# Reworked kernel start-up: finer-grained first loads on two queues, warm-up matmuls, and a reordered prologue on the PE, Vector and Pool engines

A Trainium2 kernel in raw Bass, reviewed for correctness before it was run.

## The reference

~~~python
import numpy as np
import jax
import jax.numpy as jnp
def _softmax(x, axis=-1):
    return jax.nn.softmax(x, axis=axis)
def _gelu(x):
    return jax.nn.gelu(x, approximate=True)
def _silu(x):
    return jax.nn.silu(x)
def _sigmoid(x):
    return jax.nn.sigmoid(x)
def _layernorm(x, axis=-1, eps=1e-05):
    m = jnp.mean(x, axis=axis, keepdims=True)
    v = jnp.var(x, axis=axis, keepdims=True)
    return (x - m) / jnp.sqrt(v + eps)
def _scatter_add(tgt, idx, src, axis=0):
    return tgt.at[idx].add(src)
def _segment_sum(src, seg, n):
    return jax.ops.segment_sum(src, seg, n)
kernel_name = 'mk_flamingo_gated_d1_seqx_r4_573a83'
def setup_inputs(seed: int=0):
    np.random.seed(seed)
    _w = jnp.asarray
    def _rec_inputs():
        import jax
        import jax.numpy as jnp
        _rk = jax.random.key(seed)
        x = -0.0002928 + 1 * jax.random.normal(jax.random.fold_in(_rk, 1), (16, 128, 256), jnp.float32)
        _lenS = 128 - jax.random.randint(jax.random.fold_in(_rk, 7), (16,), 0, max(1, 128 // 4) + 1, jnp.int32)
        _lenS2 = 128 - jax.random.randint(jax.random.fold_in(_rk, 8), (16,), 0, max(1, 128 // 4) + 1, jnp.int32)
        _ctx_1024P = jax.random.normal(jax.random.fold_in(_rk, 11), (16, 16, 256), jnp.float32)
        _ctx_1024c = jax.random.dirichlet(jax.random.fold_in(_rk, 511), 0.3 * jnp.ones((16,), jnp.float32), (16, 128))
        _ctx_1024t = jnp.einsum('bsk,bkd->bsd', _ctx_1024c, _ctx_1024P)
        _ctx_1024t = _ctx_1024t * jax.lax.rsqrt(jnp.mean(jnp.square(_ctx_1024t)) + 1e-12) * 0.953939
        ctx_1024 = -1.39393e-06 + 0.999914 * (_ctx_1024t + 0.3 * jax.random.normal(jax.random.fold_in(_rk, 611), (16, 128, 256), jnp.float32))
        _g = jax.random.normal(jax.random.fold_in(_rk, 9001), (2, 1), jnp.float32)
        _g = jnp.sign(_g) * jnp.maximum(jnp.abs(_g), 1.0) + (_g == 0) * 1.0
        g_xattn = _g[0]
        g_ffn = _g[1]
        return (x, ctx_1024, g_xattn, g_ffn)
    x, ctx_1024, g_xattn, g_ffn = _rec_inputs()
    def _L0_xattn_setup():
        import jax, jax.numpy as jnp
        import numpy as np
        D_MODEL = 256
        NHEAD = 16
        D_HEAD = D_MODEL // NHEAD
        B, L = (2, 512)
        key = jax.random.key(seed)
        ks = jax.random.split(key, 11)
        s = 1.0 / np.sqrt(D_MODEL)
        return {'Q': jax.random.normal(ks[0], (B, L, D_MODEL), jnp.float32), 'K': jax.random.normal(ks[1], (B, L, D_MODEL), jnp.float32), 'V': jax.random.normal(ks[2], (B, L, D_MODEL), jnp.float32), 'Wq': jax.random.normal(ks[3], (D_MODEL, D_MODEL), jnp.float32) * s, 'bq': jax.random.normal(ks[4], (D_MODEL,), jnp.float32) * 0.01, 'Wk': jax.random.normal(ks[5], (D_MODEL, D_MODEL), jnp.float32) * s, 'bk': jax.random.normal(ks[6], (D_MODEL,), jnp.float32) * 0.01, 'Wv': jax.random.normal(ks[7], (D_MODEL, D_MODEL), jnp.float32) * s, 'bv': jax.random.normal(ks[8], (D_MODEL,), jnp.float32) * 0.01, 'Wo': jax.random.normal(ks[9], (D_MODEL, D_MODEL), jnp.float32) * s, 'bo': jax.random.normal(ks[10], (D_MODEL,), jnp.float32) * 0.01}
    _L0_xattn_all = _L0_xattn_setup()
    _L0_xattn_in = {k: v for k, v in _L0_xattn_all.items() if k in ('Wq', 'bq', 'Wk', 'bk', 'Wv', 'bv', 'Wo', 'bo')}
    del _L0_xattn_all
    def _L0_ffn_setup():
        import jax, jax.numpy as jnp
        import numpy as np
        B, T, D = (2, 256, 256)
        E = 16
        H = 512
        K = 2
        HS = H * 2
        key = jax.random.key(seed)
        ks = jax.random.split(key, 16)
        s = 0.02
        f32 = jnp.float32
        return {'x': jax.random.normal(ks[0], (B, T, D), f32), 'Wg': jax.random.normal(ks[1], (D, E), f32) * s, 'W1': jax.random.normal(ks[2], (E, D, H), f32) * s, 'b1': jax.random.normal(ks[3], (E, H), f32) * s, 'W11': jax.random.normal(ks[4], (E, D, H), f32) * s, 'b11': jax.random.normal(ks[5], (E, H), f32) * s, 'W2': jax.random.normal(ks[6], (E, H, D), f32) * s, 'b2': jax.random.normal(ks[7], (E, D), f32) * s, 'Ws1': jax.random.normal(ks[8], (D, HS), f32) * s, 'bs1': jax.random.normal(ks[9], (HS,), f32) * s, 'Ws11': jax.random.normal(ks[10], (D, HS), f32) * s, 'bs11': jax.random.normal(ks[11], (HS,), f32) * s, 'Ws2': jax.random.normal(ks[12], (HS, D), f32) * s, 'bs2': jax.random.normal(ks[13], (D,), f32) * s}
    _L0_ffn_all = _L0_ffn_setup()
    _L0_ffn_in = {k: v for k, v in _L0_ffn_all.items() if k in ('Wg', 'W1', 'b1', 'W11', 'b11', 'W2', 'b2', 'Ws1', 'bs1', 'Ws11', 'bs11', 'Ws2', 'bs2')}
    del _L0_ffn_all
    return {'x': x, 'ctx_1024': ctx_1024, 'g_xattn': g_xattn, 'g_ffn': g_ffn, 'L0_xattn_Wq': _L0_xattn_in['Wq'], 'L0_xattn_bq': _L0_xattn_in['bq'], 'L0_xattn_Wk': _L0_xattn_in['Wk'], 'L0_xattn_bk': _L0_xattn_in['bk'], 'L0_xattn_Wv': _L0_xattn_in['Wv'], 'L0_xattn_bv': _L0_xattn_in['bv'], 'L0_xattn_Wo': _L0_xattn_in['Wo'], 'L0_xattn_bo': _L0_xattn_in['bo'], 'L0_ffn_Wg': _L0_ffn_in['Wg'], 'L0_ffn_W1': _L0_ffn_in['W1'], 'L0_ffn_b1': _L0_ffn_in['b1'], 'L0_ffn_W11': _L0_ffn_in['W11'], 'L0_ffn_b11': _L0_ffn_in['b11'], 'L0_ffn_W2': _L0_ffn_in['W2'], 'L0_ffn_b2': _L0_ffn_in['b2'], 'L0_ffn_Ws1': _L0_ffn_in['Ws1'], 'L0_ffn_bs1': _L0_ffn_in['bs1'], 'L0_ffn_Ws11': _L0_ffn_in['Ws11'], 'L0_ffn_bs11': _L0_ffn_in['bs11'], 'L0_ffn_Ws2': _L0_ffn_in['Ws2'], 'L0_ffn_bs2': _L0_ffn_in['bs2']}
def reference(x, ctx_1024, g_xattn, g_ffn, L0_xattn_Wq, L0_xattn_bq, L0_xattn_Wk, L0_xattn_bk, L0_xattn_Wv, L0_xattn_bv, L0_xattn_Wo, L0_xattn_bo, L0_ffn_Wg, L0_ffn_W1, L0_ffn_b1, L0_ffn_W11, L0_ffn_b11, L0_ffn_W2, L0_ffn_b2, L0_ffn_Ws1, L0_ffn_bs1, L0_ffn_Ws11, L0_ffn_bs11, L0_ffn_Ws2, L0_ffn_bs2):
    import jax
    import jax.numpy as jnp
    def _L0_xattn_ref(Q, K, V, Wq, bq, Wk, bk, Wv, bv, Wo, bo):
        import jax, jax.numpy as jnp
        import numpy as np
        D_MODEL = 256
        NHEAD = 16
        D_HEAD = D_MODEL // NHEAD
        B, L = (2, 512)
        b, l, _ = Q.shape
        q = (Q @ Wq.T + bq).reshape(b, l, NHEAD, D_HEAD)
        k = (K @ Wk.T + bk).reshape(b, l, NHEAD, D_HEAD)
        v = (V @ Wv.T + bv).reshape(b, l, NHEAD, D_HEAD)
        scale = jnp.asarray(1.0 / np.sqrt(D_HEAD), q.dtype)
        scores = jnp.einsum('bqhd,bkhd->bhqk', q, k) * scale
        attn = jax.nn.softmax(scores, axis=-1)
        out = jnp.einsum('bhqk,bkhd->bqhd', attn, v)
        out = out.reshape(b, l, D_MODEL)
        return out @ Wo.T + bo
    def _L0_ffn_ref(x, Wg, W1, b1, W11, b11, W2, b2, Ws1, bs1, Ws11, bs11, Ws2, bs2):
        import jax, jax.numpy as jnp
        import numpy as np
        B, T, D = (2, 256, 256)
        E = 16
        H = 512
        K = 2
        HS = H * 2
        b, t, d = x.shape
        xf = x.reshape(b * t, d)
        n = xf.shape[0]
        logits = xf @ Wg
        _, topi = jax.lax.top_k(logits, K)
        mask = jnp.zeros((n, E), bool).at[jnp.arange(n)[:, None], topi].set(True)
        gates = jax.nn.softmax(jnp.where(mask, logits, -jnp.inf), axis=-1)
        y = jnp.zeros_like(xf)
        for e in range(E):
            h = jax.nn.silu(xf @ W1[e] + b1[e]) * (xf @ W11[e] + b11[e])
            y = y + (h @ W2[e] + b2[e]) * gates[:, e, None]
        z = jax.nn.silu(xf @ Ws1 + bs1) * (xf @ Ws11 + bs11) @ Ws2 + bs2
        return (y + z).reshape(b, t, d)
    x = x + jnp.tanh(g_xattn[0]) * _L0_xattn_ref(_layernorm(x, axis=-1), ctx_1024, ctx_1024, L0_xattn_Wq, L0_xattn_bq, L0_xattn_Wk, L0_xattn_bk, L0_xattn_Wv, L0_xattn_bv, L0_xattn_Wo, L0_xattn_bo)
    x = x + jnp.tanh(g_ffn[0]) * _L0_ffn_ref(_layernorm(x, axis=-1), L0_ffn_Wg, L0_ffn_W1, L0_ffn_b1, L0_ffn_W11, L0_ffn_b11, L0_ffn_W2, L0_ffn_b2, L0_ffn_Ws1, L0_ffn_bs1, L0_ffn_Ws11, L0_ffn_bs11, L0_ffn_Ws2, L0_ffn_bs2)
    return x
_drawn_inputs = setup_inputs
def setup_inputs(seed=0):
    import zlib
    import numpy as np
    out = dict(_drawn_inputs(seed))
    spreads = {}
    factors = {'L0_xattn_bq': 8.0,
     'L0_xattn_bk': 64.0,
     'L0_xattn_bv': 8.0,
     'L0_xattn_bo': 7.651,
     'L0_ffn_Wg': 3.183,
     'L0_ffn_W1': 3.88,
     'L0_ffn_b1': 8.0,
     'L0_ffn_W11': 3.843,
     'L0_ffn_b11': 8.0,
     'L0_ffn_W2': 3.826,
     'L0_ffn_b2': 4.583,
     'L0_ffn_bs1': 39.689,
     'L0_ffn_bs11': 39.864,
     'L0_ffn_bs2': 3.114}
    for name, (base, spread) in spreads.items():
        noise = np.random.default_rng([zlib.crc32(name.encode()), seed]).standard_normal(out[name].shape)
        drawn = base * np.exp(spread * noise) if base else spread * noise
        out[name] = jnp.asarray(drawn.astype(out[name].dtype))
    for name, factor in factors.items():
        out[name] = (out[name] * factor).astype(out[name].dtype)
    return out
~~~

## The kernel before

This version passed the check below.

Parts that the change does not touch are left out, as marked.

~~~python
from contextlib import ExitStack
import concourse.bass as bass
from concourse import mybir
P = 128
F32 = mybir.dt.float32
F32R = mybir.dt.float32r
I32 = mybir.dt.int32
U32 = mybir.dt.uint32
ALU = mybir.AluOpType
ACT = mybir.ActivationFunctionType
AX = mybir.AxisListType
TILES = 16
D = 256
DC = D // P
CTX = 128
NH = 16
DH = D // NH
HG = P // DH
RT = 2
RH = HG // RT
CW = 2 * DH
E = 16
HID = 512
HC = HID // P
SHID = 1024
SC = SHID // P
HALVES = SHID // HID
EPS = 1e-5
SCALE = DH ** -0.5
PAIRS = TILES // 2
UNITS = 4
TOKENS = TILES * P
TOPK = 2
BLOCKS = (TOPK * TOKENS + E * (P - 1)) // P
ROWS = BLOCKS * P
XBUFS = 4
AHEAD = 6
LOOPED = (BLOCKS - 1 - AHEAD) // 4 * 4
ITEMS = E + 2
USLOTS = 2
WSLOTS = 3
UCOLS = 2 * DC * HID
DCOLS = HC * D
BCOLS = 2 * HID + D
ZROWS = WSLOTS * DCOLS // D
ZDMAS = -(-BLOCKS // ZROWS)
GROUP = 4
PIECES = 2 * (PAIRS - 4)
GATHERS = 8
NEXT_PIECES = 4
PAD = TILES // 2
EARLY = 2 * (PAIRS - 1)
C_ID, C_TRI, C_ONE, C_HM = 0, P, 2 * P, 3 * P
C_IE = C_HM + HG
C_IB = C_IE + E
C_IT = C_IB + BLOCKS
CONSTS = C_IT + TILES
B_Q, B_K, B_V, B_S1, B_S11 = 0, DC, 2 * DC, 3 * DC, 3 * DC + SC
BIASES = 3 * DC + 2 * SC
def flamingo_layer(nc, x, ctx_t, attn_w, col_bias, bo, g_xattn, g_ffn, w_gate, up_w, down_w, expert_bias,
                   bs2, consts, out):
    es = ExitStack()
    with es:
        def sb(name, shape, dt=F32):
            return es.enter_context(nc.sbuf_tensor(name, shape, dt))
        def sem(name):
            return es.enter_context(nc.semaphore(name))
        sorted_x = nc.dram_tensor("sorted_x", (ROWS, D), F32, kind="Internal").ap()
        sorted_y = nc.dram_tensor("sorted_y", (ROWS, D), F32, kind="Internal").ap()
        big = es.enter_context(nc.psum_tensor("big", [P, 2, 2, 512], F32))
        mid = es.enter_context(nc.psum_tensor("mid", [P, 2, 512], F32))
        work = es.enter_context(nc.psum_tensor("work", [P, 512], F32))
        last = es.enter_context(nc.psum_tensor("last", [P, 512], F32))
        zbank = (last, work)
        const = sb("const", [P, CONSTS])
        ident = const[:, C_ID:C_ID + P]
        bias = sb("bias", [P, BIASES])
        tanh_g = sb("tanh_g", [P, 2])
        gates_in = sb("gates_in", [P, 2])
        x_all = sb("x_all", [P, TILES, D])
        xf_all = sb("xf_all", [P, TILES, D])
        xfT_hi = sb("xfT_hi", [P, DC, TOKENS], F32R)
# ... lines 83 to 85 left out
        u_lo = sb("u_lo", [P, USLOTS, UCOLS], F32R)
        dring = sb("dring", [P, WSLOTS, DCOLS])
        bring = sb("bring", [P, WSLOTS, BCOLS])
        xsT_hi = sb("xsT_hi", [P, 2, D], F32R)
# ... lines 90 to 107 left out
        ARENA = 16128
# ... lines 109 to 116 left out
        pT = part(2 * 4 * P).rearrange("p (g h q) -> p g h q", g=2, h=4)
        wqkvo = part(4 * DC * D).rearrange("p (w c n) -> p w c n", w=4, c=DC)
        vpad = part(2 * UNITS * HG * CW).rearrange("p (s u h c) -> p s u h c", s=2, u=UNITS, h=HG)
        xn = part(2 * D).rearrange("p (b n) -> p b n", b=2)
        xnT = part(DC * 2 * P).rearrange("p (c n) -> p c n", c=DC)
        ctxT = part(DC * 2 * CTX).rearrange("p (c n) -> p c n", c=DC)
        ctxT_1 = part(DC * 2 * CTX).rearrange("p (c n) -> p c n", c=DC)
        qT = part(DC * 2 * P).rearrange("p (c n) -> p c n", c=DC)
# ... lines 125 to 130 left out
        sil = part(2 * 512).rearrange("p (s n) -> p s n", s=2)
        rt = part(4 * TILES * E).rearrange("p (i n) -> p i n", i=4)
        blk_cmp = part(BLOCKS * E).rearrange("p (b e) -> p b e", e=E)
        taken[0] -= (4 * TILES + BLOCKS) * E
        blocks_at = taken[0]
        hb1 = part(2 * HID).rearrange("p (s n) -> p s n", s=2)
        hb11 = part(2 * HID).rearrange("p (s n) -> p s n", s=2)
        gg = part(2 * HID).rearrange("p (s n) -> p s n", s=2)
        gT = part(2 * HID).rearrange("p (s c n) -> p s c n", s=2, c=HC)
        xs = part(XBUFS * D).rearrange("p (s n) -> p s n", s=XBUFS)
        ysb = part(2 * D).rearrange("p (s n) -> p s n", s=2)
        raw = part(2 * UCOLS).rearrange("p (s n) -> p s n", s=2)
        gs_hi = u_hi[:, 0, 0:2 * 512].rearrange("p (s n) -> p s n", s=2)
        gs_lo = u_lo[:, 0, 0:2 * 512].rearrange("p (s n) -> p s n", s=2)
        d_hi, d_lo = u_hi[:, 0, 2 * 512:UCOLS], u_lo[:, 0, 2 * 512:UCOLS]
        last_bank = (last, work, mid[:, 0, :], mid[:, 1, :])
        raw_first = dring[:, 1:WSLOTS, :].rearrange("p s n -> p (s n)")
        yg_a = xf_all[:, :, :].rearrange("p (t k) n -> p t k n", k=TOPK)
        yg_b = arena[:, blocks_at:blocks_at + GATHERS * TOPK * D].rearrange("p (t k n) -> p t k n", t=GATHERS, k=TOPK)
        xfs = sb("xfs", [P, 2, D])
        xfT = sb("xfT", [P, DC, 2 * P])
        wg_pad = sb("wg_pad", [P, DC, P])
        stats = sb("stats", [P, 2, 6])
        mv1 = sb("mv1", [P, 2, 2])
        mv2 = sb("mv2", [P, 2, 2])
        ve1 = sb("ve1", [P, 2])
        ve2 = sb("ve2", [P, 2])
        rs1 = sb("rs1", [P, 2])
        rs2 = sb("rs2", [P, 2])
        mhalf = sb("mhalf", [P, 1])
        carrier = sb("carrier", [P, 1])
        pool_mark = sb("pool_mark", [P, 1])
        head_mask = sb("head_mask", [P, RH])
        nmax = sb("nmax", [P, 2, HG])
        rsum = sb("rsum", [P, 2, HG])
        rinv = sb("rinv", [P, 2, HG])
        gT_ready = sem("gT_ready")
        kT_ready = sem("kT_ready")
        qT_ready = sem("qT_ready")
        xfT_kept = sem("xfT_kept")
        xfT_ps = sem("xfT_ps")
        xfT_ready = sem("xfT_ready")
        xnT_ps = sem("xnT_ps")
        xnT_ready = sem("xnT_ready")
        xsT_ready = sem("xsT_ready")
        const_loaded = sem("const_loaded")
        bias_loaded = sem("bias_loaded")
        x_head_loaded = sem("x_head_loaded")
        x_next_loaded = sem("x_next_loaded")
        x_loaded = sem("x_loaded")
        ctx_loaded = sem("ctx_loaded")
        qk_w_loaded = sem("qk_w_loaded")
        vo_w_loaded = sem("vo_w_loaded")
        gate_in_loaded = sem("gate_in_loaded")
        wg_loaded = sem("wg_loaded")
        bo_loaded = sem("bo_loaded")
        raw_first_loaded = sem("raw_first_loaded")
        raw_even = sem("raw_even")
        raw_odd = sem("raw_odd")
        hi_done = sem("hi_done")
        next_hi = sem("next_hi")
        d_hi_done = sem("d_hi_done")
        d_split = sem("d_split")
        gs_hi_ready = sem("gs_hi_ready")
        gs_lo_ready = sem("gs_lo_ready")
        gs_used = sem("gs_used")
        split_done = sem("split_done")
        xfT_hi_kept = sem("xfT_hi_kept")
# ... lines 199 to 204 left out
        mask_ready = sem("mask_ready")
        xs_zero = sem("xs_zero")
        dve_step = sem("dve_step")
        ln1_var = sem("ln1_var")
# ... lines 209 to 213 left out
        q_ps = sem("q_ps")
        v_ps = sem("v_ps")
        v_copied = sem("v_copied")
        bo_ready = sem("bo_ready")
# ... lines 218 to 274 left out
        gathered_12 = sem("gathered_12")
        gathered = (gathered_0, gathered_4, gathered_8, gathered_12)
        combined = sem("combined")
        gates_ready = sem("gates_ready")
        stored = sem("stored")
        def chunk_used(engine, n):
            h, c = divmod(n, HC)
            if c == HC - 1:
                engine.wait_ge(z_ps, TILES + GROUP * (h + 1))
            else:
                engine.wait_ge(gs_used, (HC - 1) * h + c + 1)
        block = es.enter_context(nc.Block())
        LAST = PAIRS - 1
        @block.sync
        def _(sp):
            sp.dma_start(x_all[:, 0:2, :], x[:, 0:2, :]).then_inc(x_head_loaded, 16)
            sp.dma_start(const[:, :], consts).then_inc(const_loaded, 16)
            sp.dma_start(ctxT, ctx_t[0]).then_inc(ctx_loaded, 16)
            sp.dma_start(wqkvo[:, 0:2], attn_w[:, 0:2]).then_inc(qk_w_loaded, 16)
            sp.dma_start(bias[:, :], col_bias).then_inc(bias_loaded, 16)
            sp.dma_start(x_all[:, 2:4, :], x[:, 2:4, :]).then_inc(x_next_loaded, 16)
            sp.dma_start(wqkvo[:, 2:4], attn_w[:, 2:4]).then_inc(vo_w_loaded, 16)
            sp.dma_start(x_all[:, 4:TILES, :], x[:, 4:TILES, :]).then_inc(x_loaded, 16)
            sp.dma_start(bo_bc, bo.partition_broadcast(P)).then_inc(bo_loaded, 16)
            sp.dma_start(gates_in[:, 0:1], g_xattn.partition_broadcast(P)).then_inc(gate_in_loaded, 16)
            sp.dma_start(gates_in[:, 1:2], g_ffn.partition_broadcast(P)).then_inc(gate_in_loaded, 16)
            sp.wait_ge(wg_zero, 1)
            sp.dma_start(wg_pad[:, :, 0:E], w_gate).then_inc(wg_loaded, 16)
            def load_raw(i):
                sp.dma_start(raw[:, i % 2, :], up_w[i]).then_inc(raw_odd if i % 2 else raw_even, 16)
            def load_down(i):
                done = w_odd if i % 2 else w_even
                sp.dma_start(dring[:, i % WSLOTS, :], down_w[i]).then_inc(done, 16)
                if 0 < i <= E:
                    sp.dma_start(bring[:, i % WSLOTS, :], expert_bias[i - 1].partition_broadcast(P)).then_inc(done, 16)
            sp.wait_ge(exps_done, 1)
            sp.wait_ge(xs_zero, 1)
            for r in range(0, BLOCKS, ZROWS):
                n = min(ZROWS, BLOCKS - r)
                sp.dma_start(sorted_x[r * P:(r + n) * P, :].rearrange("(p t) n -> p t n", p=P),
                             dring[:, :, :].rearrange("p s (t n) -> p (s t) n", n=D)[:, 0:n, :]).then_inc(zeroed, 16)
            sp.wait_ge(ctx_loaded, 48)
            sp.wait_ge(zeroed, 16 * ZDMAS)
            sp.dma_start(raw_first, up_w[0]).then_inc(raw_first_loaded, 16)
# ... lines 319 to 350 left out
            for t in range(TILES - 2):
                sp.wait_ge(combined, t + 1)
                sp.wait_ge(z_taken, TILES + t + 1)
                sp.dma_start(out[:, t, :], x_all[:, t, :]).then_inc(stored, 16)
        @block.tensor
        def _(pe):
            mm, tr = nc.tensor.matmul, nc.tensor.transpose
            def project_xnT(j, bank=work):
                pe.wait_ge(xn_ready, 2 * j + 2)
                for b in range(2):
                    for c in range(DC):
                        i = tr(bank[:, (2 * c + b) * P:(2 * c + b + 1) * P], xn[:, b, c * P:(c + 1) * P], ident)
                i.then_inc(xnT_ps, 1)
            def project(w, src, done, bank):
                for m in range(DC):
                    for c in range(DC):
                        i = mm(bank[:, m * 2 * P:(m + 1) * 2 * P], wqkvo[:, w, c, m * P:(m + 1) * P], src[:, c, :],
                               start=(c == 0), stop=(c == DC - 1))
                i.then_inc(done, 1)
            def project_k(j):
                pe.wait_ge(ctx_loaded, 16 * j + 16)
                project(1, ctxT_1 if isinstance(j, int) and j == 1 else ctxT, k_ps, work)
            def project_q(j, bank=work):
                pe.wait_ge(xnT_ready, j + 1)
                project(0, xnT, q_ps, bank)
            def project_v(j, bank=work):
                src = ctxT_1 if isinstance(j, int) and j == 1 else ctxT
                for b in range(2):
                    for c in range(DC):
                        i = mm(bank[:, b * D:(b + 1) * D], src[:, c, b * CTX:(b + 1) * CTX], wqkvo[:, 2, c, :],
                               start=(c == 0), stop=(c == DC - 1))
                i.then_inc(v_ps, 1)
            def scores(j, u):
                b, m = divmod(u, 2)
                n = 4 * j + u
                pe.wait_ge(kblk_ready, n + 1)
                if u < DC:
                    pe.wait_ge(qT_ready, DC * j + u + 1)
                if not (isinstance(n, int) and n < 2):
                    pe.wait_ge(exps_done, n - 1)
                for r in range(RT):
                    strip = slice(r * P // RT, (r + 1) * P // RT)
                    i = mm(big[:, u % 2, r, :], qT[strip, m, b * P:(b + 1) * P],
                           kblk[strip, u % 2, :, :].rearrange("p h k -> p (h k)"), start=True, stop=True)
                i.then_inc(scores_ready, 1)
            def transpose_probs(j, u):
                n = 4 * j + u
# ... lines 398 to 400 left out
                for g in range(2):
                    if not (isinstance(n, int) and n < 1):
                        pe.wait_ge(pt_copied, 2 * n - 1 + g)
                    for h in range(4):
                        i = tr(mid[:, g, h * P:(h + 1) * P], probs[:, u % 2, 4 * g + h, :], ident)
                    i.then_inc(pt_ready, 1)
            def weigh_values(j, u, slot):
# ... lines 408 to 412 left out
                for half in range(2):
                    for s in range(P // CW):
                        h = 2 * s + half
                        i = mm(last[s * CW:(s + 1) * CW, 0:P], vpad[:, slot, u, h, :], pT[:, h // 4, h % 4, :],
                               start=(half == 0), stop=(half == 1))
                i.then_inc(av_ready, 1)
            def project_out(j, b, bank=work):
                pe.wait_ge(heads_copied, 4 * j + 2 * b + 2)
                for m in range(DC):
                    i = mm(bank[:, 0:D], outT[:, 2 * b + m, :], wqkvo[:, 3, m, :], start=(m == 0), stop=(m == DC - 1))
                i.then_inc(o_ps, 1)
            def transpose_xf(j):
# ... lines 425 to 429 left out
            def router(j):
                pe.wait_ge(xfT_ready, j + 1)
                for b in range(2):
                    for c in range(DC):
                        i = mm(work[:, b * P:(b + 1) * P], xfT[:, c, b * P:(b + 1) * P], wg_pad[:, c, :],
                               start=(c == 0), stop=(c == DC - 1))
                i.then_inc(lg_ps, 1)
            def pair(j, slot, ahead, ahead2, behind):
                for u in range(UNITS):
# ... lines 439 to 451 left out
                    if ahead and behind and u == 2:
                        pe.wait_ge(qT_ready, DC * j + 2 * DC)
                        project_v(j + 1)
                    if ahead2 and u == 3:
                        pe.wait_ge(xfT_ready, j) if behind else pe.wait_ge(qT_ready, DC * j + 2 * DC)
                        project_xnT(j + 2)
                    transpose_probs(j, u)
                    if ahead and u == 0:
                        pe.wait_ge(o_taken, 2 * j - 1) if behind else pe.wait_ge(xnT_ready, j + 2)
                        project_k(j + 1)
                    if ahead and u == 1:
                        pe.wait_ge(o_taken, 2 * j) if behind else pe.wait_ge(kT_ready, DC * j + 2 * DC)
                        project_q(j + 1)
                    if behind and u == 2:
                        pe.wait_ge(v_copied, j + 2) if ahead else pe.wait_ge(o_taken, 2 * j)
                        transpose_xf(j - 1)
                    if behind and u == 3:
                        if ahead2:
                            pe.wait_ge(xnT_ready, j + 3)
                        router(j - 1)
                    weigh_values(j, u, slot)
            pe.wait_ge(const_loaded, 16)
            project_xnT(0, mid[:, 0, :])
            pe.wait_ge(qk_w_loaded, 16)
            project_k(0)
            project_q(0, last)
            pe.wait_ge(vo_w_loaded, 16)
            project_v(0, mid[:, 1, :])
            scores(0, 0)
            scores(0, 1)
            pe.wait_ge(kT_ready, DC)
            pe.wait_ge(ctx_loaded, 32)
            project_v(1)
            pe.wait_ge(wg_loaded, 16)
            pair(0, 0, True, True, False)
            pair(1, 1, True, True, True)
            with pe.Fori(1, LAST // 2) as i:
                for q in range(2):
                    pair(2 * i + q, q, True, True, True)
            pair(LAST - 1, 0, True, False, True)
            pair(LAST, 1, False, False, True)
            def shared_up(s, c, halves=range(2)):
                h, g = divmod(s, TILES // GROUP)
                n = HC * s + c
                if n >= 2 and 0 in halves:
                    pe.wait_ge(gsh_ready, n - 1)
                slot = (ITEMS - 1) % USLOTS if h else 0
                x_hi = [xfT_hi[:, k, GROUP * P * g:GROUP * P * (g + 1)] for k in range(DC)]
                x_lo = [xfT_lo[:, k, GROUP * P * g:GROUP * P * (g + 1)] for k in range(DC)]
                for w in halves:
                    for k in range(DC):
                        o = (w * DC + k) * HID + c * P
                        w_hi, w_lo = u_hi[:, slot, o:o + P], u_lo[:, slot, o:o + P]
                        mm(big[:, c % 2, w, :], w_hi, x_hi[k], start=(k == 0), stop=False)
                        mm(big[:, c % 2, w, :], w_hi, x_lo[k], start=False, stop=False)
                        i = mm(big[:, c % 2, w, :], w_lo, x_hi[k], start=False, stop=(k == DC - 1))
                if 1 in halves:
                    i.then_inc(sh_ps, 1)
            def shared_ups(s):
                for c in range(HC):
                    shared_up(s, c)
            def shared_down(s, tiles=range(GROUP)):
                slot = (ITEMS - 1) % WSLOTS if s >= TILES // GROUP else 0
                for t in tiles:
# ... lines 516 to 518 left out
                    for c in range(HC):
                        if t == 0:
                            pe.wait_ge(gsh_ready, HC * s + c + 1)
                        i = mm(zbank[t % 2][:, 0:D], gshT[:, s % 2, c, t * P:(t + 1) * P], dring[:, slot, c * D:(c + 1) * D],
                               start=(c == 0), stop=(c == HC - 1))
                    i.then_inc(z_ps, 1)
# ... lines 525 to 536 left out
            pe.wait_ge(onehots_ready, 1)
            mm(mid[:, 1, 0:E], const[:, C_ONE:C_ONE + P], run[:, 0, PAD + TILES - 1, :], start=True, stop=True).then_inc(totals_ps, 1)
            mm(mid[:, 0, 0:E], const[:, C_TRI:C_TRI + P], run[:, 0, PAD + TILES - 1, :], start=True, stop=True).then_inc(rank_ps, 1)
            shared_up(0, 3)
            pe.wait_ge(xfT_kept, 4)
# ... lines 542 to 629 left out
            def last_down(n):
# ... lines 631 to 638 left out
                for t in range(GROUP):
# ... lines 640 to 642 left out
                    w_hi, w_lo = d_hi[:, c * D:(c + 1) * D], d_lo[:, c * D:(c + 1) * D]
                    mm(last_bank[t][:, 0:D], g_hi, w_hi, start=(c == 0), stop=False)
                    mm(last_bank[t][:, 0:D], g_hi, w_lo, start=False, stop=False)
                    i = mm(last_bank[t][:, 0:D], g_lo, w_hi, start=False, stop=(c == HC - 1))
                    if c == HC - 1:
                        i.then_inc(z_ps, 1)
                    elif t == GROUP - 1:
                        i.then_inc(gs_used, 1)
            for n in range(2, 4 * HC):
                shared_up(4 + n // HC, n % HC)
                last_down(n - 2)
            last_down(4 * HC - 2)
            last_down(4 * HC - 1)
        @block.scalar
        def _(act):
            act.wait_ge(vo_w_loaded, 16)
            act.dma_start(ctxT_1, ctx_t[1]).then_inc(ctx_loaded, 16)
            act.wait_ge(gate_in_loaded, 32)
            nc.scalar.activation(tanh_g[:, :], gates_in[:, :], ACT.Tanh).then_inc(tanh_ready, 1)
            def exps(j, u):
                n = 4 * j + u
                act.wait_ge(negmax_ready, n + 1)
                if not (isinstance(n, int) and n < 2):
                    act.wait_ge(pt_ready, 2 * n - 2)
                for h in range(HG):
                    i = nc.scalar.activation(probs[:, u % 2, h, :], big[:, u % 2, h // 4, (h % 4) * CTX:(h % 4 + 1) * CTX],
                                             ACT.Exp, bias=nmax[:, u % 2, h:h + 1], accum_out=rsum[:, u % 2, h:h + 1])
                i.then_inc(exps_done, 1)
            def copy_probs(j, u):
                n = 4 * j + u
                if not (isinstance(n, int) and n < 1):
                    act.wait_ge(av_ready, n)
                for g in range(1 if isinstance(j, int) and j == LAST and u > 0 else 2):
                    act.wait_ge(pt_ready, 2 * n + g + 1)
                    nc.scalar.activation(pT[:, g, :, :].rearrange("p h q -> p (h q)"), mid[:, g, :], ACT.Copy) \
                        .then_inc(pt_copied, 1)
            def copy_heads(j, u):
# ... lines 680 to 686 left out
            def load_context(j):
                act.wait_ge(v_ps, j)
                act.dma_start(ctxT, ctx_t[j]).then_inc(ctx_loaded, 16)
            def pair(j, ahead, ahead2, behind2):
                for u in range(UNITS):
# ... lines 692 to 734 left out
            def copy_hidden(b, p):
                act.wait_ge(gt_ps, b + 1)
                if not (isinstance(b, int) and b < 2):
                    act.wait_ge(down_ps, b - 1)
                nc.scalar.activation(gT[:, p, :, :].rearrange("p c n -> p (c n)"), mid[:, 0, :], ACT.Copy).then_inc(gT_ready, 1)
            def load_rows(b, q):
                act.wait_ge(xs_ps, b - XBUFS + 1)
# ... lines 742 to 778 left out
            for t in range(TILES - 2, TILES):
                act.wait_ge(combined, t + 1)
                act.wait_ge(z_taken, TILES + t + 1)
                act.dma_start(out[:, t, :], x_all[:, t, :]).then_inc(stored, 16)
            act.wait_ge(stored, 16 * TILES)
        @block.vector
        def _(dve):
# ... lines 786 to 794 left out
            def norm_var(src, mv, ve, b, done):
# ... lines 796 to 799 left out
                v.tensor_scalar(ve[:, b:b + 1], mv[:, b, 1:2], EPS, None, ALU.add).then_inc(done, 1)
            def ln1_stats(j, b):
                norm_var(x_all[:, 2 * j + b, :], mv1, ve1, b, ln1_var)
            def ln1_apply(j, b):
# ... lines 804 to 806 left out
                v.tensor_scalar(xn[:, b, :], x_all[:, 2 * j + b, :], mv1[:, b, 0:1], rs1[:, b:b + 1],
                                ALU.subtract, ALU.mult).then_inc(xn_ready, 1)
            def add_attention(j, b, bank=work):
                n = 2 * j + b
                dve.wait_ge(o_ps, n + 1)
# ... lines 812 to 818 left out
            def ln2_apply(j, b):
# ... lines 820 to 823 left out
                v.tensor_scalar(xfs[:, b, :], x_all[:, n, :], mv2[:, b, 0:1], rs2[:, b:b + 1],
                                ALU.subtract, ALU.mult).then_inc(xf_ready, 1)
            def row_max(j, u):
                n = 4 * j + u
                dve.wait_ge(scores_ready, n + 1)
# ... lines 829 to 840 left out
            def copy_upper(j, u):
                n = 4 * j + u
                dve.wait_ge(av_ready, n)
                dve.wait_ge(pt_ready, 2 * n + 2)
                v.tensor_copy(pT[:, 1, :, :].rearrange("p h q -> p (h q)"), mid[:, 1, :]).then_inc(pt_copied, 1)
            def copy_xnT(j, bank=work):
                dve.wait_ge(xnT_ps, j + 1)
                if not (isinstance(j, int) and j < 1):
                    dve.wait_ge(q_ps, j)
                v.tensor_copy(xnT.rearrange("p c n -> p (c n)"), bank[:, :]).then_inc(xnT_ready, 1)
            def copy_k(j):
                dve.wait_ge(k_ps, j + 1)
                if not (isinstance(j, int) and j < 1):
                    dve.wait_ge(kblk_ready, 4 * j)
                for m in range(DC):
                    v.tensor_scalar(kT[:, m, :], work[:, m * 2 * P:(m + 1) * 2 * P], bias[:, B_K + m:B_K + m + 1], None, ALU.add) \
                        .then_inc(kT_ready, 1)
            def copy_q(j, bank=work):
                dve.wait_ge(q_ps, j + 1)
                if not (isinstance(j, int) and j < 1):
                    dve.wait_ge(scores_ready, 4 * j)
                for m in range(DC):
                    v.tensor_scalar(qT[:, m, :], bank[:, m * 2 * P:(m + 1) * 2 * P], bias[:, B_Q + m:B_Q + m + 1], SCALE,
                                    ALU.add, ALU.mult).then_inc(qT_ready, 1)
            def copy_v(j, slot, bank=work):
                dve.wait_ge(v_ps, j + 1)
                if not (isinstance(j, int) and j < 2):
                    dve.wait_ge(av_ready, 4 * j - 4)
                v.tensor_copy(vpad[:, slot, :, :, :].rearrange("p u (s a) (b c) -> p (u s) (a b) c", a=2, b=2)[:, :, 0::3, :],
                              bank[:, :].rearrange("p (s a c) -> p s a c", a=2, c=DH)).then_inc(v_copied, 1)
            def copy_xfT(j):
                dve.wait_ge(xfT_ps, j + 1)
                if not (isinstance(j, int) and j < 1):
                    dve.wait_ge(lg_ps, j)
                    dve.wait_ge(xfT_kept, j)
                v.tensor_copy(xfT[:, :, :].rearrange("p c n -> p (c n)"), work[:, :]).then_inc(xfT_ready, 1)
            def choose_copy(j):
                dve.wait_ge(lg_ps, j + 1)
# ... lines 879 to 941 left out
            def pair(j, slot, ahead, behind, ahead2):
                for u in range(UNITS):
# ... lines 944 to 951 left out
                    if u < 2:
                        row_max(j, u + 2)
                    elif ahead:
                        row_max(j + 1, u - 2)
                    if u < UNITS - 1:
                        row_inv(j, u + 1)
# ... lines 958 to 963 left out
                    if ahead2 and u == 0:
                        ln1_stats(j + 2, 0)
                    if ahead and u < 2:
                        (copy_k, copy_q)[u](j + 1)
                    if ahead2 and u == 1:
                        ln1_stats(j + 2, 1)
                    if behind and u < 2:
                        ln2_apply(j - 1, u)
                    if ahead2 and u == 1:
                        ln1_apply(j + 2, 0)
                    if ahead and behind and u == 2:
                        copy_v(j + 1, 1 - slot)
                    if behind and u == 2:
                        copy_xfT(j - 1)
                    if ahead2 and u == 2:
                        ln1_apply(j + 2, 1)
                    if behind and u == 3:
                        choose_copy(j - 1)
                        choose(j - 1)
            v.memset(oh[:, 0:PAD, :], 0.0)
            v.memset(run[:, :, 0:PAD, :], 0.0)
            v.memset(pre[:, :, :], 0.0)
            v.memset(mhalf[:, :], -0.5).then_inc(half_ready, 1)
            v.memset(wg_pad[:, :, :], 0.0).then_inc(wg_zero, 1)
            v.memset(vpad, 0.0).then_inc(vpad_zero, 1)
            dve.wait_ge(x_head_loaded, 16)
            for b in range(2):
                ln1_stats(0, b)
            for b in range(2):
                ln1_apply(0, b)
            copy_xnT(0, mid[:, 0, :])
            dve.wait_ge(x_next_loaded, 16)
            for b in range(2):
                ln1_stats(1, b)
            dve.wait_ge(bias_loaded, 16)
            copy_k(0)
            copy_q(0, last)
            dve.wait_ge(vpad_zero, 1)
            copy_v(0, 0, mid[:, 1, :])
            row_max(0, 0)
            for b in range(2):
                ln1_apply(1, b)
            row_max(0, 1)
            copy_v(1, 1)
            row_inv(0, 0)
            dve.wait_ge(x_loaded, 16)
            dve.wait_ge(tanh_ready, 1)
            pair(0, 0, True, False, True)
            pair(1, 1, True, True, True)
            before = links[0]
            LINKS = 2 * (2 * 2 + 2 * 2 + 1)
            with dve.Fori(1, LAST // 2) as i:
                base[0] = (i - 1) * LINKS
                for q in range(2):
                    pair(2 * i + q, q, True, True, True)
            assert links[0] - before == LINKS, links[0] - before
            base[0] = (LAST // 2 - 2) * LINKS
            pair(LAST - 1, 0, True, True, False)
            pair(LAST, 1, False, True, False)
            def copy_rows(b, p):
                dve.wait_ge(xs_ps, b + 1)
                if not (isinstance(b, int) and b < 2):
                    dve.wait_ge(up_ps, b - 1)
                v.tensor_copy(xsT_hi[:, p, :], work[:, 0:D]).then_inc(rows_hi, 1)
                dve.wait_ge(rows_hi, b + 1)
                v.tensor_tensor(xsT_lo[:, p, :], work[:, 0:D], xsT_hi[:, p, :], ALU.subtract).then_inc(xsT_ready, 1)
            def shared_hidden(s, chunks):
                for c in chunks:
# ... lines 1032 to 1038 left out
            def add_shared(s, tiles=range(GROUP)):
                h, g = divmod(s, TILES // GROUP)
                for t in tiles:
# ... lines 1042 to 1047 left out
                    v.scalar_tensor_tensor(out=x_all[:, tile, :], in0=bank[:, 0:D], scalar=tanh_g[:, 1:2],
                                           in1=x_all[:, tile, :], op0=ALU.mult, op1=ALU.add).then_inc(z_taken, 1)
                    dve.wait_ge(z_taken, n + 1)
            for b in range(2):
# ... lines 1052 to 1070 left out
            ROUND = float(1 << 23)
            AT = E // 2
# ... lines 1073 to 1137 left out
            def add_out_bias(b, p):
                slot = slot_of(b)
                dve.wait_ge(down_ps, b + 1)
                if not (isinstance(b, int) and b < 2):
                    dve.wait_ge(y_st_odd if p else y_st_even, 8 * (b - p))
                v.tensor_tensor(ysb[:, p, :], mid[:, 1, 0:D], bring[:, slot, 2 * HID:BCOLS], ALU.add).then_inc(y_ready, 1)
            dve.wait_ge(table_ready, 1)
            def slot(n, q, rows, ahead):
# ... lines 1146 to 1206 left out
        def _(pool):
            g = nc.gpsimd
            def rstd1(j, tiles=slice(0, 2)):
                pool.wait_ge(ln1_var, 2 * j + tiles.stop)
                if not (isinstance(j, int) and j < 1):
# ... lines 1212 to 1261 left out
            def pair(j, ahead, behind, ahead2, behind2, split_first=False):
# ... lines 1263 to 1265 left out
                for u in range(UNITS):
# ... lines 1267 to 1273 left out
                        normalise(j, u + 1)
                    elif ahead:
                        normalise(j + 1, 0)
                    if behind and u < 2:
                        rstd2(j - 1, u)
                    if behind2 and u == 0:
                        keep_xfT(j - 2)
                        keep_choice(j - 2)
                    if ahead2 and u == 1:
                        rstd1(j + 2)
                    if u == 2:
                        bias_x(j)
                        if split_first:
                            piece(1)
            pool.wait_ge(half_ready, 1)
            g.memset(dring[:, :, :], 0.0).then_inc(xs_zero, 1)
            for b in range(2):
                rstd1(0, slice(b, b + 1))
            rstd1(1)
            pool.wait_ge(const_loaded, 16)
            g.tensor_tensor(head_mask[:, :], const[:, C_HM:C_HM + RH], const[:, C_HM + RH:C_HM + HG], ALU.add).then_inc(mask_ready, 1)
            pool.wait_ge(mask_ready, 1)
            spread_keys(0, 0)
            spread_keys(0, 1)
            spread_keys(0, 2)
            pool.wait_ge(bo_loaded, 16)
            pool.wait_ge(tanh_ready, 1)
            g.tensor_tensor(bo_g, bo_bc, tanh_g[:, 0:1].to_broadcast([P, D]), ALU.mult).then_inc(bo_ready, 1)
            normalise(0, 0)
            pool.wait_ge(bo_ready, 1)
            pair(0, True, False, True, False)
            pair(1, True, True, True, False)
            with pool.Fori(2, LAST - 2) as j:
                pair(j, True, True, True, True, True)
            pair(LAST - 2, True, True, True, True, True)
            pair(LAST - 1, True, True, False, True)
            pair(LAST, False, True, False, True)
            keep_xfT(LAST - 1)
            for b in range(2):
                rstd2(LAST, b)
            pool.wait_ge(onehots_ready, 1)
# ... lines 1315 to 1347 left out
            pool.wait_ge(w_odd, 32 * (ITEMS // 2 - 1) + 16)
            g.tensor_copy(d_hi, dring[:, (ITEMS - 1) % WSLOTS, :]).then_inc(d_hi_done, 1)
            pool.wait_ge(d_hi_done, 1)
            g.tensor_tensor(d_lo, dring[:, (ITEMS - 1) % WSLOTS, :], d_hi, ALU.subtract).then_inc(d_split, 1)
            pool.wait_ge(y_st_even, 16 * ((BLOCKS + 1) // 2))
            pool.wait_ge(y_st_odd, 16 * (BLOCKS // 2))
# ... lines 1354 to 1361 left out
def kernel(x, ctx_1024, g_xattn, g_ffn, L0_xattn_Wq, L0_xattn_bq, L0_xattn_Wk, L0_xattn_bk, L0_xattn_Wv, L0_xattn_bv,
# ... lines 1363 to 1403 left out
    for name, a in ins.items():
        arrays[f"{name}_dram"] = a = np.ascontiguousarray(a)
        args.append(nc.dram_tensor(f"{name}_dram", a.shape, mybir.dt.from_np(a.dtype), kind="ExternalInput").ap())
    args.append(nc.dram_tensor("out_dram", (P, TILES, D), F32, kind="ExternalOutput").ap())
# ... lines 1408 to 1411 left out
~~~

## The change

The change shortens the time before the first attention pair runs. The head loads of x, the constants and the four attention weights are split into smaller DMAs, each with its own semaphore, and shared between the SP and ACT queues so that each engine waits only for what it needs. Ten matmuls on a zeroed tile keep the tensor array busy while the first loads arrive. The prologue of each engine is reordered so that the first scores and row maxima come earlier and less urgent work comes later.

~~~diff
--- before.py
+++ after.py
@@ -49,8 +49,9 @@
 GATHERS = 8
 NEXT_PIECES = 4
 PAD = TILES // 2
 EARLY = 2 * (PAIRS - 1)
+WARM = 10
 C_ID, C_TRI, C_ONE, C_HM = 0, P, 2 * P, 3 * P
 C_IE = C_HM + HG
 C_IB = C_IE + E
 C_IT = C_IB + BLOCKS
@@ -142,8 +143,9 @@
         raw = part(2 * UCOLS).rearrange("p (s n) -> p s n", s=2)
         gs_hi = u_hi[:, 0, 0:2 * 512].rearrange("p (s n) -> p s n", s=2)
         gs_lo = u_lo[:, 0, 0:2 * 512].rearrange("p (s n) -> p s n", s=2)
         d_hi, d_lo = u_hi[:, 0, 2 * 512:UCOLS], u_lo[:, 0, 2 * 512:UCOLS]
+        zeros = oh[:, 0:PAD, :].rearrange("p t e -> p (t e)")
         last_bank = (last, work, mid[:, 0, :], mid[:, 1, :])
         raw_first = dring[:, 1:WSLOTS, :].rearrange("p s n -> p (s n)")
         yg_a = xf_all[:, :, :].rearrange("p (t k) n -> p t k n", k=TOPK)
         yg_b = arena[:, blocks_at:blocks_at + GATHERS * TOPK * D].rearrange("p (t k n) -> p t k n", t=GATHERS, k=TOPK)
@@ -172,16 +174,21 @@
         xfT_ready = sem("xfT_ready")
         xnT_ps = sem("xnT_ps")
         xnT_ready = sem("xnT_ready")
         xsT_ready = sem("xsT_ready")
+        ident_loaded = sem("ident_loaded")
         const_loaded = sem("const_loaded")
         bias_loaded = sem("bias_loaded")
-        x_head_loaded = sem("x_head_loaded")
+        x_first_loaded = sem("x_first_loaded")
+        x_second_loaded = sem("x_second_loaded")
         x_next_loaded = sem("x_next_loaded")
         x_loaded = sem("x_loaded")
         ctx_loaded = sem("ctx_loaded")
-        qk_w_loaded = sem("qk_w_loaded")
-        vo_w_loaded = sem("vo_w_loaded")
+        k_w_loaded = sem("k_w_loaded")
+        q_w_loaded = sem("q_w_loaded")
+        v_w_loaded = sem("v_w_loaded")
+        o_w_loaded = sem("o_w_loaded")
+        warm_zero = sem("warm_zero")
         gate_in_loaded = sem("gate_in_loaded")
         wg_loaded = sem("wg_loaded")
         bo_loaded = sem("bo_loaded")
         raw_first_loaded = sem("raw_first_loaded")
@@ -286,15 +293,15 @@
         block = es.enter_context(nc.Block())
         LAST = PAIRS - 1
         @block.sync
         def _(sp):
-            sp.dma_start(x_all[:, 0:2, :], x[:, 0:2, :]).then_inc(x_head_loaded, 16)
-            sp.dma_start(const[:, :], consts).then_inc(const_loaded, 16)
-            sp.dma_start(ctxT, ctx_t[0]).then_inc(ctx_loaded, 16)
-            sp.dma_start(wqkvo[:, 0:2], attn_w[:, 0:2]).then_inc(qk_w_loaded, 16)
+            sp.dma_start(x_all[:, 0, :], x[:, 0, :]).then_inc(x_first_loaded, 16)
+            sp.dma_start(const[:, C_ID:C_ID + P], consts[:, C_ID:C_ID + P]).then_inc(ident_loaded, 16)
+            sp.dma_start(wqkvo[:, 1], attn_w[:, 1]).then_inc(k_w_loaded, 16)
             sp.dma_start(bias[:, :], col_bias).then_inc(bias_loaded, 16)
+            sp.dma_start(wqkvo[:, 2], attn_w[:, 2]).then_inc(v_w_loaded, 16)
+            sp.dma_start(const[:, C_ID + P:CONSTS], consts[:, C_ID + P:CONSTS]).then_inc(const_loaded, 16)
             sp.dma_start(x_all[:, 2:4, :], x[:, 2:4, :]).then_inc(x_next_loaded, 16)
-            sp.dma_start(wqkvo[:, 2:4], attn_w[:, 2:4]).then_inc(vo_w_loaded, 16)
             sp.dma_start(x_all[:, 4:TILES, :], x[:, 4:TILES, :]).then_inc(x_loaded, 16)
             sp.dma_start(bo_bc, bo.partition_broadcast(P)).then_inc(bo_loaded, 16)
             sp.dma_start(gates_in[:, 0:1], g_xattn.partition_broadcast(P)).then_inc(gate_in_loaded, 16)
             sp.dma_start(gates_in[:, 1:2], g_ffn.partition_broadcast(P)).then_inc(gate_in_loaded, 16)
@@ -372,15 +379,16 @@
                 project(1, ctxT_1 if isinstance(j, int) and j == 1 else ctxT, k_ps, work)
             def project_q(j, bank=work):
                 pe.wait_ge(xnT_ready, j + 1)
                 project(0, xnT, q_ps, bank)
-            def project_v(j, bank=work):
+            def project_v(j, bank=work, halves=range(2)):
                 src = ctxT_1 if isinstance(j, int) and j == 1 else ctxT
-                for b in range(2):
+                for b in halves:
                     for c in range(DC):
                         i = mm(bank[:, b * D:(b + 1) * D], src[:, c, b * CTX:(b + 1) * CTX], wqkvo[:, 2, c, :],
                                start=(c == 0), stop=(c == DC - 1))
-                i.then_inc(v_ps, 1)
+                if 1 in halves:
+                    i.then_inc(v_ps, 1)
             def scores(j, u):
                 b, m = divmod(u, 2)
                 n = 4 * j + u
                 pe.wait_ge(kblk_ready, n + 1)
@@ -469,20 +477,27 @@
                         if ahead2:
                             pe.wait_ge(xnT_ready, j + 3)
                         router(j - 1)
                     weigh_values(j, u, slot)
-            pe.wait_ge(const_loaded, 16)
+            pe.wait_ge(warm_zero, 1)
+            for n in range(WARM):
+                mm(work[:, 0:PAD * E], zeros, zeros, start=True, stop=True)
+            pe.wait_ge(ident_loaded, 16)
             project_xnT(0, mid[:, 0, :])
-            pe.wait_ge(qk_w_loaded, 16)
+            pe.wait_ge(k_w_loaded, 16)
             project_k(0)
+            pe.wait_ge(q_w_loaded, 16)
             project_q(0, last)
-            pe.wait_ge(vo_w_loaded, 16)
-            project_v(0, mid[:, 1, :])
+            pe.wait_ge(v_w_loaded, 16)
+            project_v(0, mid[:, 1, :], [0])
             scores(0, 0)
             scores(0, 1)
+            project_v(0, mid[:, 1, :], [1])
             pe.wait_ge(kT_ready, DC)
             pe.wait_ge(ctx_loaded, 32)
             project_v(1)
+            pe.wait_ge(o_w_loaded, 16)
+            pe.wait_ge(const_loaded, 16)
             pe.wait_ge(wg_loaded, 16)
             pair(0, 0, True, True, False)
             pair(1, 1, True, True, True)
             with pe.Fori(1, LAST // 2) as i:
@@ -654,10 +669,15 @@
             last_down(4 * HC - 2)
             last_down(4 * HC - 1)
         @block.scalar
         def _(act):
-            act.wait_ge(vo_w_loaded, 16)
+            act.dma_start(x_all[:, 1, :], x[:, 1, :]).then_inc(x_second_loaded, 16)
+            act.dma_start(ctxT, ctx_t[0]).then_inc(ctx_loaded, 16)
+            act.dma_start(wqkvo[:, 0], attn_w[:, 0]).then_inc(q_w_loaded, 16)
+            act.wait_ge(ctx_loaded, 16)
+            act.wait_ge(v_w_loaded, 16)
             act.dma_start(ctxT_1, ctx_t[1]).then_inc(ctx_loaded, 16)
+            act.dma_start(wqkvo[:, 3], attn_w[:, 3]).then_inc(o_w_loaded, 16)
             act.wait_ge(gate_in_loaded, 32)
             nc.scalar.activation(tanh_g[:, :], gates_in[:, :], ACT.Tanh).then_inc(tanh_ready, 1)
             def exps(j, u):
                 n = 4 * j + u
@@ -979,32 +999,33 @@
                         ln1_apply(j + 2, 1)
                     if behind and u == 3:
                         choose_copy(j - 1)
                         choose(j - 1)
-            v.memset(oh[:, 0:PAD, :], 0.0)
+            v.memset(oh[:, 0:PAD, :], 0.0).then_inc(warm_zero, 1)
             v.memset(run[:, :, 0:PAD, :], 0.0)
             v.memset(pre[:, :, :], 0.0)
             v.memset(mhalf[:, :], -0.5).then_inc(half_ready, 1)
             v.memset(wg_pad[:, :, :], 0.0).then_inc(wg_zero, 1)
             v.memset(vpad, 0.0).then_inc(vpad_zero, 1)
-            dve.wait_ge(x_head_loaded, 16)
-            for b in range(2):
-                ln1_stats(0, b)
+            dve.wait_ge(x_first_loaded, 16)
+            ln1_stats(0, 0)
+            dve.wait_ge(x_second_loaded, 16)
+            ln1_stats(0, 1)
             for b in range(2):
                 ln1_apply(0, b)
             copy_xnT(0, mid[:, 0, :])
-            dve.wait_ge(x_next_loaded, 16)
-            for b in range(2):
-                ln1_stats(1, b)
             dve.wait_ge(bias_loaded, 16)
             copy_k(0)
+            dve.wait_ge(x_next_loaded, 16)
+            ln1_stats(1, 0)
             copy_q(0, last)
+            ln1_stats(1, 1)
+            row_max(0, 0)
+            row_max(0, 1)
             dve.wait_ge(vpad_zero, 1)
             copy_v(0, 0, mid[:, 1, :])
-            row_max(0, 0)
             for b in range(2):
                 ln1_apply(1, b)
-            row_max(0, 1)
             copy_v(1, 1)
             row_inv(0, 0)
             dve.wait_ge(x_loaded, 16)
             dve.wait_ge(tanh_ready, 1)
@@ -1285,18 +1306,17 @@
                         bias_x(j)
                         if split_first:
                             piece(1)
             pool.wait_ge(half_ready, 1)
-            g.memset(dring[:, :, :], 0.0).then_inc(xs_zero, 1)
             for b in range(2):
                 rstd1(0, slice(b, b + 1))
-            rstd1(1)
             pool.wait_ge(const_loaded, 16)
             g.tensor_tensor(head_mask[:, :], const[:, C_HM:C_HM + RH], const[:, C_HM + RH:C_HM + HG], ALU.add).then_inc(mask_ready, 1)
             pool.wait_ge(mask_ready, 1)
             spread_keys(0, 0)
             spread_keys(0, 1)
             spread_keys(0, 2)
+            rstd1(1)
             pool.wait_ge(bo_loaded, 16)
             pool.wait_ge(tanh_ready, 1)
             g.tensor_tensor(bo_g, bo_bc, tanh_g[:, 0:1].to_broadcast([P, D]), ALU.mult).then_inc(bo_ready, 1)
             normalise(0, 0)
~~~

## The check

The check is the build for the chip, then a run in the instruction-level simulator with its race detector on. The run must end, and the outputs must be finite and agree with the reference within bounds. The ways it can end:

A. it passes
B. a data race: two accesses to the same memory (SBUF, PSUM or DRAM) that nothing orders, a PSUM bank conflict among them
C. a semaphore race: a wait that different increments can meet, or an increment or clear that is not ordered with a wait and can change what the wait sees
D. deadlock or hang: instructions wait on each other for ever, whether the build finds the cycle, the simulator stops, or the run times out
E. NaN or inf turns up in an output or on the way
F. wrong values: finite, but they differ from the reference by more than the check allows
G. a read of memory that was never written or still holds another tile's data, or an access out of bounds
H. the build refuses the kernel: no space, an operand or instruction that the hardware rules do not allow, or a check of the builder such as low-precision accumulation
I. the chip stops the program with an error

## The review, before the run

**Least trusted: `xs_zero` and the zeroing of `dring`.** The old Pool prologue held `g.memset(dring[:, :, :], 0.0).then_inc(xs_zero, 1)`. The last hunk deletes it and adds only `rstd1(1)` further down.

The hunk goes from 18 lines to 17: two removed, one added. The line offsets of all hunks chain without a gap, so the memset does not reappear elsewhere. No other visible line increments `xs_zero`.

The consumer is unchanged. SP still runs `sp.wait_ge(exps_done, 1)` and then `sp.wait_ge(xs_zero, 1)`. The semaphore now stays at 0, so SP stops there for good.

Behind that wait on SP's in-order stream are:
- the ZDMAS = 4 zero-fills of `sorted_x` (47 blocks, 12 per DMA);
- `sp.dma_start(raw_first, up_w[0]).then_inc(raw_first_loaded, 16)`;
- the later SP work, down to most of the output stores.

The weight splitting on Pool starts from `raw_first`, probably through `piece(1)` inside the pairs from 2 on. If so, Pool stalls in mid-attention and the other engines follow. At the latest PE stalls at the shared expert. ACT's final `act.wait_ge(stored, 16 * TILES)` cannot be met.

The zero-fill DMA that would read an unwritten `dring` is never issued, so the stop comes before any uninitialised read.

**Could a race appear earlier in the prologue?**
- `ctx_loaded`: ACT loads context 0, waits for 16, and only then issues context 1. The counts 16, 32 and 48 stay unambiguous.
- Weights: K, Q, V and O each have a semaphore. PE waits for each before first use, and for `o_w_loaded` before `pair(0, ...)`.
- `const`: PE waits for `ident_loaded` before transposing and for `const_loaded` before the pairs. Pool waits for `const_loaded` before `head_mask`. Vector inherits this order through `kblk_ready` and `scores_ready` before `choose`.
- `x_all` tiles 0 and 1: `ln1_stats(0, 0)` and `ln1_stats(0, 1)` follow their own loads. Pool inherits the order through `ln1_var`.
- Warm-up matmuls: `zeros` is 8 × 16 = 128 columns, memset before `warm_zero`. They write `work[:, 0:128]`, which PE overwrites in order with `project_k(0)` (`start=True`). Nobody reads the warm result.
- Split `project_v(0)`: both halves lie in bank `mid[:, 1, :]`, and the first group is closed before the second starts. `v_ps` rises once, after half 1, and `copy_v` waits for it.
- `mid` reuse by `transpose_probs(0, 0)`: the probabilities need `row_inv(0, 0)`, which follows `copy_v(0)` in Vector order, so the reordering stays covered.
- `work` reuse by `project_v(1)`: it follows `pe.wait_ge(kT_ready, DC)`.
- Banks: `row_max(0, 0)` reads `big[:, 0]` while PE writes `big[:, 1]`, which is another bank.

**Could the reordering itself form a cycle?** Pool's `rstd1(1)` now follows `spread_keys(0, 2)`, which needs `scores(0, 0)`. That needs `copy_q(0)`, which Vector issues before `ln1_apply(1, b)`. `copy_v(0)` needs project_v half 1 after `scores(0, 1)`, which needs `spread_keys(0, 1)`. This chain is acyclic. `ln1_stats(1, *)` runs before the Pool work that needs it.

**Build limits.** There are five more semaphores, by the visible list still below the 256 on the core, of which some are reserved. The new slices keep their shapes. `oh` must be defined in the omitted lines above its use, since the remaining definitions are visible. Numerics are untouched.

The prologue looks sound, but the one wait without a producer is decisive.

Chances: A 3%, B 2%, C 1%, D 91%, E 0.5%, F 0.5%, G 1%, H 1%, I 0%.

Forecast: D.

## The result

The version deadlocked.

~~~text
DeadlockException: Deadlock detected!
simulate(): machine quiescent with 6 timeline(s) still parked — deadlock:
  core 0 I-4298: parked on SemWait { wait: SyncWait { sync_type: semaphore, id: 164, ant_name: Some("pt_ready"), wait_mode: sem_ge_reg, wait_value: None, wait_reg: Some("Activation_tmp_4295") }, receive_overhead_ns: 8 }
  core 0 I-4300: parked on DeviceAcquire { device: Engine { engine: Activation, component: WAIT_STAGE }, role: OTHER, parts: DeviceParts { mask: 65535, mode: 0 } }
  core 0 I-5173: parked on SemWait { wait: SyncWait { sync_type: semaphore, id: 149, ant_name: Some("ln2_rstd"), wait_mode: sem_ge_reg, wait_value: None, wait_reg: Some("DVE_tmp_5104") }, receive_overhead_ns: 11 }
  core 0 I-67: parked on SemWait { wait: SyncWait { sync_type: semaphore, id: 144, ant_name: Some("xs_zero"), wait_mode: sem_ge_imm, wait_value: Some(1), wait_reg: None }, receive_overhead_ns: 0 }
  core 0 I-7603: parked on SemWait { wait: SyncWait { sync_type: semaphore, id: 162, ant_name: Some("probs_ready"), wait_mode: sem_ge_reg, wait_value: None, wait_reg: Some("PE_tmp_789") }, receive_overhead_ns: 12 }
  core 0 I-7917: parked on SemWait { wait: SyncWait { sync_type: semaphore, id: 125, ant_name: Some("raw_first_loaded"), wait_mode: sem_ge_imm, wait_value: Some(16), wait_reg: None }, receive_overhead_ns: 8 }
  The program has branches, so an instruction said to be still to come may never run.
  Core 0: SP is stuck at I-67 (DMACopy, kernel.py:321): xs_zero (Sem144) is 0 and must be >= 1. Nothing found on this core adds to it.
  Core 0: PE is stuck at I-7603 (FusedRegOps, just before kernel.py:413): probs_ready (Sem162) is 9 and must be >= 10. PL I-7043 (TensorTensor, kernel.py:1260) would add 1, but comes 6 instructions after I-7917, where PL is stuck; 14 more instructions would add to it.
  Core 0: PL is stuck at I-7917 (FusedRegOps, just before kernel.py:1278): raw_first_loaded (Sem125) is 0 and must be >= 16. SP I-73 (DMACopy, kernel.py:325) would add 16, but comes 5 instructions after I-67, where SP is stuck.
  Core 0: ACT is stuck at I-4298 (Activation, kernel.py:697): pt_ready (Sem164) is 18 and must be >= 19. PE I-751 (Matmult, kernel.py:413) adds 1 on each pass of its loop, and PE is stuck in that loop at I-7603; 31 more instructions would add to it.
  Core 0: DVE is stuck at I-5173 (RegisterAlu, just before kernel.py:844): ln2_rstd (Sem149) is 2 and must be >= 3. PL I-7052 (TensorTensor, kernel.py:1240) would add 1, but comes 9 instructions after I-7917, where PL is stuck; 9 more instructions would add to it.
~~~

## The repair

A later version passed the same check. Against the failing version:

~~~diff
--- before.py
+++ after.py
@@ -1300,18 +1300,19 @@
                     if behind2 and u == 0:
                         keep_xfT(j - 2)
                         keep_choice(j - 2)
                     if ahead2 and u == 1:
                         rstd1(j + 2)
                     if u == 2:
                         bias_x(j)
                         if split_first:
                             piece(1)
+            g.memset(dring[:, :, :], 0.0).then_inc(xs_zero, 1)
             pool.wait_ge(half_ready, 1)
             for b in range(2):
                 rstd1(0, slice(b, b + 1))
             pool.wait_ge(const_loaded, 16)
             g.tensor_tensor(head_mask[:, :], const[:, C_HM:C_HM + RH], const[:, C_HM + RH:C_HM + HG], ALU.add).then_inc(mask_ready, 1)
             pool.wait_ge(mask_ready, 1)
             spread_keys(0, 0)
             spread_keys(0, 1)
             spread_keys(0, 2)
~~~

## Why

**The fault.** The last hunk of the change drops this Pool line and puts it nowhere else:

`g.memset(dring[:, :, :], 0.0).then_inc(xs_zero, 1)`

The consumer on SP stays: `sp.wait_ge(exps_done, 1)`, then `sp.wait_ge(xs_zero, 1)`, then the loop of zero-fill DMAs from `dring` into `sorted_x`. With the memset gone, `xs_zero` has no producer. The tool says so for SP at I-67: "xs_zero (Sem144) is 0 and must be >= 1. Nothing found on this core adds to it."

**How the stop spreads.** This is not a cycle. It is a chain that ends at a wait with no producer.

1. SP: I-67 stands before I-73, the DMA that adds 16 to `raw_first_loaded`. SP never reaches I-73.
2. Pool: I-7917 waits for `raw_first_loaded` to reach 16. It stands 6 instructions before I-7043, which would add to `probs_ready`, and 9 before I-7052, which would add to `ln2_rstd`.
3. PE: it waits for `probs_ready` to reach 10 and sees 9. Units 0 to 8 are done, and the tenth is n = 4 * 2 + 1 = 9, which is unit 1 of pair 2.
4. ACT: it waits for `pt_ready` to reach 19 and sees 18. In `pe`'s transposes each unit adds two, so 18 is nine units. 19 is `2 * n + g + 1` with n = 9 and g = 0, in `copy_probs`. PE, stuck earlier in its code, would supply it.
5. Vector: `ln2_rstd` is 2 and must be 3. Pool's pair 1 supplied two through `rstd2(0, u)`. The third is `rstd2(1, 0)` in pair 2 at u = 0, behind Pool's wait.

Taken together the counts place Pool in pair 2, the first trip of `pool.Fori(2, LAST - 2)`, before `normalise(2, 1)`. The visible `piece(1)` at `u == 2` comes later, so the blocking wait lies in left-out lines. Its text is not shown.

**The repair.** The one added line removes the fault. It restores the increment that SP waits for. It also restores the zeros that the SP DMAs copy out of `dring`, so it is a cure and does not merely satisfy the checker. Deleting SP's wait instead would have let those DMAs read a buffer with no visible earlier write (not run).

The repaired line stands before `pool.wait_ge(half_ready, 1)`, where the older version had it after. The memset does not use `mhalf`, so it needs no such wait. Either place lets SP go on, since both come before Pool's first dependence on SP's later work. The old place in this version was not run.

Everything else in the change is kept by the version that passed: the split loads, the ten warm-up matmuls, the halved `project_v(0)`, the Vector order and the moved `rstd1(1)`. None of it is the cause.

**Not settled.** The evidence does not show why the zeroing was dropped from the prologue or what the left-out Pool lines say.

## On a chip

Yes: nothing would raise `xs_zero`, so SP would wait for ever and the run would end in an execution timeout. This rests on the code and on the Trainium skill's page Debugging Trainium Hangs, which lists an unsatisfiable semaphore wait among the causes of a kernel hang; no chip run is shown.

## The review in hindsight

The review was right in letter and in cause. The deciding step was to treat the deleted line as a lost producer and then look for its waiter: "The consumer is unchanged. SP still runs `sp.wait_ge(exps_done, 1)` and then `sp.wait_ge(xs_zero, 1)`." Counting the hunk from 18 lines to 17, and seeing that the offsets left no room elsewhere, closed the possibility that the memset had only moved.

It also traced the path correctly from SP to the `raw_first` load and on to Pool in mid-attention, and it cleared the reordered prologue, which the passing repair keeps.

One detail was off, and it was marked as probable: "probably through `piece(1)` inside the pairs from 2 on". The counts show Pool stopping in pair 2 before `normalise(2, 1)`, ahead of the `piece(1)` call at `u == 2`. The wait it met is in lines left out, so this could not be read beforehand and does not affect the forecast.

## What to carry to other kernels

When a change reorders or thins out a prologue, list every removed line that carries a `then_inc` and find its new home or the removal of every wait on it. A wait that loses its only producer stops the rest of its in-order engine stream, so follow what stands behind it to see which other engines stop. Check too what data the removed instruction wrote: here the same line gave both the signal and the zeros that a later DMA copies.
